# A change to a kernel

A Trainium2 kernel in Tile for eight cores. Each change is traced through the code before it is run; then its result is given, and at the end why.

## The inputs

From the reference program:

~~~python
kernel_name = 'mk_audio_tower_d1_tok_audfeat512_r4_164f15'
~~~

The reference program's inputs, by name, type and shape, before any split over the cores:

~~~text
x: bfloat16 [64, 512, 128]
L0_tok_W0: bfloat16 [128, 1024]
L0_tok_b0: bfloat16 [128]
L0_tok_pos0: bfloat16 [1, 127, 128]
L0_tok_W1: bfloat16 [128, 2048]
L0_tok_b1: bfloat16 [128]
L0_tok_pos1: bfloat16 [1, 63, 128]
L0_tok_W2: bfloat16 [128, 4096]
L0_tok_b2: bfloat16 [128]
L0_tok_pos2: bfloat16 [1, 31, 128]
L0_tok_scale_emb: bfloat16 [3, 128]
L0_attn_W_qkv: bfloat16 [128, 1536]
L0_attn_W_out: bfloat16 [512, 128]
L0_attn_b_out: bfloat16 [128]
L0_ffn_gate_w: bfloat16 [8, 128]
L0_ffn_gate_b: bfloat16 [8]
L0_ffn_sw1: bfloat16 [2, 512, 128]
L0_ffn_sb1: bfloat16 [2, 512]
L0_ffn_sw2: bfloat16 [2, 128, 512]
L0_ffn_sb2: bfloat16 [2, 128]
L0_ffn_rw1: bfloat16 [8, 512, 128]
L0_ffn_rb1: bfloat16 [8, 512]
L0_ffn_rw2: bfloat16 [8, 128, 512]
L0_ffn_rb2: bfloat16 [8, 128]
~~~

## The kernel

This version passes the check below.

~~~python
import numpy as np
import concourse.tile as tile
from concourse import mybir, bass
AX = ("core_a", "core_b", "hbm")
BF = mybir.dt.bfloat16
F32 = mybir.dt.float32
H16 = mybir.dt.float16
ALU = mybir.AluOpType
ACT = mybir.ActivationFunctionType
X = mybir.AxisListType.X
NT = 221
G = 4
GC = 2 * NT
SEG = [(0, 127, 4, 8), (127, 63, 8, 16), (190, 31, 16, 32)]
def input_shard_spec():
    return {"x": (AX, None, None)}
def kernel(tc, ins, outs):
    nc = tc.nc
    out = outs[0]
    PS = bass.MemoryType.PSUM
    from contextlib import ExitStack
    es = ExitStack()
    with es:
        cp = es.enter_context(tc.tile_pool(name="const", bufs=1))
        wk = es.enter_context(tc.tile_pool(name="work", bufs=2))
        zp = es.enter_context(tc.tile_pool(name="zp", bufs=4, space=PS))
        mp = es.enter_context(tc.tile_pool(name="mp", bufs=3, space=PS))
        rp = es.enter_context(tc.tile_pool(name="rp", bufs=1, space=PS))
        ident = nc.inline_tensor(np.eye(128, dtype=np.float32), name="ident_np")
        idb = cp.tile([128, 128], BF, name="idb")
        nc.gpsimd.dma_start(idb[:], ident[:])
        idh = cp.tile([128, 128], H16, name="idh")
        nc.vector.tensor_copy(idh[:], idb[:])
        mhalf = cp.tile([128, 4], F32, name="mhalf")
        nc.vector.memset(mhalf[:], -0.5)
        ones1 = cp.tile([1, 128], BF, name="ones1")
        nc.vector.memset(ones1[:], 1.0)
        xT = cp.tile([128, 1, 4096], BF, name="xT")
        WT = [cp.tile([128, 8 * 2 ** i, 128], BF, name=f"WT{i}") for i in range(3)]
        xf = ins["x"].rearrange("b t f -> (b t) f")
        nc.sync.dma_start_transpose(xT[:, :, 0:2048], xf[0:2048, :])
        for i in range(3):
            nc.sync.dma_start_transpose(WT[i][:], ins[f"L0_tok_W{i}"][:, :])
        xv = xT[:].rearrange("p o (b t) -> p (o b) t", t=512)
        posT = cp.tile([128, NT], F32, name="posT")
        for i, (o, n, s, T) in enumerate(SEG):
            pt = cp.tile([128, 128], BF, name=f"pt{i}")
            nc.gpsimd.dma_start(pt[:n, :], ins[f"L0_tok_pos{i}"][0, :, :])
            bs = cp.tile([128, 2], BF, name=f"bs{i}")
            nc.gpsimd.dma_start(bs[:, 0:1], ins[f"L0_tok_b{i}"][:].rearrange("(d o) -> d o", o=1))
            nc.gpsimd.dma_start(bs[:, 1:2], ins["L0_tok_scale_emb"][i, :].rearrange("(d o) -> d o", o=1))
            ps = mp.tile([128, 512], BF, name="mm")
            nc.tensor.transpose(ps[:, :n], pt[:n, :], idb[:n, :n])
            bsum = wk.tile([128, 1], F32, name="bsum")
            nc.vector.tensor_tensor(bsum[:], bs[:, 0:1], bs[:, 1:2], op=ALU.add)
            nc.vector.tensor_scalar(posT[:, o:o + n], ps[:, :n], bsum[:], None, op0=ALU.add)
        wqkv = cp.tile([128, 1536], BF, name="wqkv")
        nc.gpsimd.dma_start(wqkv[:], ins["L0_attn_W_qkv"][:, :])
        hT = cp.tile([128, 8, 256], H16, name="hT")
        nc.vector.memset(hT[:, :, NT:], 0.0)
        hTok = cp.tile([128, 8, 2, 128], H16, name="hTok")
        h2 = cp.tile([128, 8, 2, 128], F32, name="h2")
        fin = cp.tile([128, 8, 256], BF, name="fin")
        W1T = cp.tile([128, 10, 512], BF, name="W1T")
        W2T = cp.tile([128, 4, 10, 128], BF, name="W2T")
        b1T = cp.tile([128, 40], F32, name="b1T")
        gwT = cp.tile([128, 8], BF, name="gwT")
        gb = cp.tile([128, 8], BF, name="gb")
        sb2 = cp.tile([2, 128], BF, name="sb2")
        ones2 = cp.tile([2, 128], BF, name="ones2")
        rb2 = cp.tile([8, 128], BF, name="rb2")
        def load_ffn():
            nc.sync.dma_start_transpose(W1T[:, 0:2, :].rearrange("p e f -> p (e f)").unsqueeze(1), ins["L0_ffn_sw1"].rearrange("e f d -> (e f) d"))
            nc.sync.dma_start_transpose(W1T[:, 2:10, :].rearrange("p e f -> p (e f)").unsqueeze(1), ins["L0_ffn_rw1"].rearrange("e f d -> (e f) d"))
            nc.sync.dma_start_transpose(W2T[:, :, 0:2, :].rearrange("p c e d -> p c (e d)"), ins["L0_ffn_sw2"].rearrange("e d f -> (e d) f"))
            nc.sync.dma_start_transpose(W2T[:, :, 2:10, :].rearrange("p c e d -> p c (e d)"), ins["L0_ffn_rw2"].rearrange("e d f -> (e d) f"))
            b1n = cp.tile([40, 128], BF, name="b1n")
            nc.scalar.dma_start(b1n[0:8, :], ins["L0_ffn_sb1"].rearrange("e (c p) -> (e c) p", p=128))
            nc.scalar.dma_start(b1n[8:40, :], ins["L0_ffn_rb1"].rearrange("e (c p) -> (e c) p", p=128))
            ps = mp.tile([128, 512], BF, name="mm")
            nc.tensor.transpose(ps[:, :40], b1n[:], idb[:40, :40])
            nc.vector.tensor_copy(b1T[:], ps[:, :40])
            gwn = cp.tile([8, 128], BF, name="gwn")
            nc.scalar.dma_start(gwn[:], ins["L0_ffn_gate_w"][:, :])
            ps = mp.tile([128, 512], BF, name="mm")
            nc.tensor.transpose(ps[:, :8], gwn[:], idb[:8, :8])
            nc.vector.tensor_copy(gwT[:], ps[:, :8])
            nc.scalar.dma_start(gb[:], ins["L0_ffn_gate_b"].rearrange("(o d) -> o d", o=1).to_broadcast([128, 8]))
            nc.scalar.dma_start(sb2[:], ins["L0_ffn_sb2"][:, :])
            nc.vector.memset(ones2[:], 1.0)
            nc.scalar.dma_start(rb2[:], ins["L0_ffn_rb2"][:, :])
        def embed(H, step=4):
            for i, (o, n, s, T) in enumerate(SEG):
                ps = mp.tile([128, 512], F32, name="mm")
                for t in range(T):
                    nc.tensor.matmul(ps[:, :4 * n].rearrange("p (b n) -> p b n", b=4), WT[i][:, t, :],
                                     xv[:, 4 * H:4 * H + 4, t:t + s * (n - 1) + 1:s], start=t == 0, stop=t == T - 1)
                    if t % step == step - 1 and t < T - 1:
                        yield
                for g in range(2):
                    ov = hT[:, 4 * H + 2 * g:4 * H + 2 * g + 2, o:o + n]
                    iv = ps[:, 2 * g * n:2 * (g + 1) * n].rearrange("p (b n) -> p b n", b=2)
                    pv = posT[:, o:o + n].unsqueeze(1).to_broadcast([128, 2, n])
                    nc.vector.tensor_tensor(ov, iv, pv, op=ALU.add)
                yield
        def layernorm(src, dst, tag, n=4):
            st = wk.tile([128, 4, 6], F32, name="st" + tag)
            mv = wk.tile([128, 4, 2], F32, name="mv" + tag)
            for c in range(n):
                nc.vector.bn_stats(st[:, c, :], src[:, c, :])
            for c in range(n):
                nc.vector.bn_aggr(mv[:, c, :], st[:, c, :])
            rs = wk.tile([128, 4], F32, name="rs" + tag)
            nc.gpsimd.tensor_scalar(rs[:, :n], mv[:, :n, 1], 1e-5, None, op0=ALU.add)
            nc.gpsimd.tensor_tensor(rs[:, :n], rs[:, :n], mhalf[:, :n], op=ALU.pow)
            yield
            for c in range(n):
                nc.vector.tensor_scalar(dst[:, c, :], src[:, c, :], mv[:, c, 0:1], rs[:, c:c + 1], op0=ALU.subtract, op1=ALU.mult)
        def run(*gens):
            gens = [list_steps(x) for x in gens]
            pos = [0.0] * len(gens)
            live = [True] * len(gens)
            while any(live):
                k = min((i for i in range(len(gens)) if live[i]), key=lambda i: pos[i])
                try:
                    if len(gens[k]) > 2:
                        with tc.high_priority(offset=gens[k][2]):
                            next(gens[k][0])
                    else:
                        next(gens[k][0])
                    pos[k] += 1.0 / gens[k][1]
                except StopIteration:
                    live[k] = False
        def list_steps(x):
            return x
        def take(it, n):
            for _ in range(n):
                try:
                    yield next(it)
                except StopIteration:
                    return
        run((embed(0, 99), 3))
        wout = cp.tile([128, 4, 128], BF, name="wout")
        nc.gpsimd.dma_start(wout[:], ins["L0_attn_W_out"].rearrange("(c p) d -> p c d", p=128))
        bout = cp.tile([128, 128], BF, name="bout")
        nc.gpsimd.dma_start(bout[:], ins["L0_attn_b_out"].rearrange("(o d) -> o d", o=1).to_broadcast([128, 128]))
        NA = 4
        Abuf = [cp.tile([128, 8, 256], H16, name=f"A{i}") for i in range(NA)]
        for a in Abuf:
            nc.vector.memset(a[:], 0.0)
        k8 = np.arange(1, 9, dtype=np.float32)
        invk_np = nc.inline_tensor(np.tile(1.0 / k8, (128, 4)).astype(np.float32), name="invk_np")
        invk = cp.tile([128, 32], F32, name="invk")
        nc.gpsimd.dma_start(invk[:], invk_np[:])
        rst_np = nc.inline_tensor(np.tile((np.arange(8) != 0).astype(np.float32), (128, 4)), name="rst_np")
        rst = cp.tile([128, 32], F32, name="rst")
        nc.gpsimd.dma_start(rst[:], rst_np[:])
        def const(name, arr, dt):
            t = cp.tile(list(arr.shape), dt, name=name)
            src = nc.inline_tensor(np.ascontiguousarray(arr.astype(np.float32)), name=name + "_np")
            nc.gpsimd.dma_start(t[:], src[:])
            return t
        r128 = np.arange(128)
        tri = const("tri", r128[:, None] < r128[None, :], H16)
        iota16 = const("iota16", np.tile(np.arange(1, 17), (128, 1)), F32)
        hmask = const("hmask", -1.0 * ((r128[:, None] // 16) == (np.arange(512)[None, :] // 64)).reshape(128, 4, 128), F32)
        k16 = np.arange(16)
        invk16 = const("invk16", np.tile(1.0 / (k16 + 1), (128, 1)), F32)
        rst16 = const("rst16", np.tile(k16 != 0, (128, 1)), F32)
        ones128 = cp.tile([128, 128], H16, name="ones128")
        nc.vector.memset(ones128[:], 1.0)
        errA = cp.tile([128, 8, 16], F32, name="errA")
        errS = cp.tile([128, 8], F32, name="errS")
        c8b = [cp.tile([128, 2, 8, 8], F32, name=f"c8_{i}") for i in range(2)]
        ntb = [cp.tile([128, 2, 8], F32, name=f"nt_{i}") for i in range(2)]
        smb = [cp.tile([128, 2, 8], F32, name=f"sm8_{i}") for i in range(2)]
        Pzb = [cp.tile([128, 2, 4, 64], H16, name=f"Pz_{i}") for i in range(2)]
        for i in range(2):
            nc.gpsimd.memset(c8b[i][:], 0.0)
            nc.gpsimd.memset(ntb[i][:], -1.0)
            nc.gpsimd.memset(smb[i][:], 0.0)
            nc.gpsimd.memset(Pzb[i][:], 0.0)
        ebase = cp.tile([128, 32], F32, name="ebase")
        nc.gpsimd.memset(ebase[:], float(np.e))
        qkv = {}
        OTs = {}
        ATd = {}
        IM = (128, NT - 128)
        xnTs = {}
        lastT = [None]
        def tk(t, b0, nb):
            return t[:, b0:b0 + nb].rearrange("p b c d -> p (b c) d")
        def preA(g):
            hg = tk(hTok, 2 * g, 2)
            hTf = hT[:, 2 * g:2 * g + 2].rearrange("p b t -> p (b t)")
            if g == 0:
                pt = mp.tile([128, 512], H16, name="mm")
                for c in range(4):
                    nc.tensor.transpose(pt[:, c * 128:(c + 1) * 128], hTf[:, c * 128:(c + 1) * 128], idh[:])
                nc.scalar.copy(hg.rearrange("p c d -> p (c d)"), pt[:])
            else:
                nc.sync.dma_start_transpose(hg, hTf)
            yield
            xn = wk.tile([128, 4, 128], H16, name="xn")
            yield from layernorm(hg, xn[:], "1")
            nc.gpsimd.tensor_tensor(tk(h2, 2 * g, 2), hg, bout[:].unsqueeze(1).to_broadcast([128, 4, 128]), op=ALU.add)
            xnT = wk.tile([128, 512], H16, name="xnT")
            xnTs[g] = xnT
            if g == 0:
                pt = mp.tile([128, 512], H16, name="mm")
                for c in range(4):
                    nc.tensor.transpose(pt[:, c * 128:(c + 1) * 128], xn[:, c, :], idh[:])
                nc.scalar.copy(xnT[:], pt[:])
            else:
                for c in range(4):
                    lastT[0] = nc.sync.dma_start_transpose(xnT[:, c * 128:(c + 1) * 128].unsqueeze(1), xn[:, c, :])
            yield
        def preB(g):
            xnT = xnTs[g]
            qk = wk.tile([128, 8, GC], H16, name="qk")
            v = wk.tile([128, 2, 2, 512], H16, name="v")
            qkv[g] = (qk, v)
            work = [("q", c, 0) for c in (0, 4, 1, 5, 2, 6, 3, 7)] + [("v", b, jc) for b in range(2) for jc in range(2)]
            for i in range(0, 12, 2):
                for kind, c, jc in work[i:i + 2]:
                    ps = mp.tile([128, 512], F32, name="mm")
                    if kind == "q":
                        nc.tensor.matmul(ps[:, :GC].rearrange("p (b n) -> p b n", b=2), wqkv[:, c * 128:(c + 1) * 128], xnT[:].rearrange("p (b t) -> p b t", b=2)[:, :, :NT], start=True, stop=True)
                        nc.scalar.activation(qk[:, c, :], ps[:, :GC], ACT.Copy, scale=0.125 if c < 4 else 1.0)
                    else:
                        nc.tensor.matmul(ps[:IM[jc], :], xnT[:, c * 256 + jc * 128:c * 256 + jc * 128 + IM[jc]], wqkv[:, 1024:1536], start=True, stop=True)
                        nc.scalar.activation(v[:IM[jc], c, jc, :], ps[:IM[jc], :], ACT.Copy)
                yield
        def s1all():
            zs = {}
            def zmm(q):
                B, r = divmod(q, 4)
                it, quad = divmod(r, 2)
                g, b = divmod(B, 2)
                qk = qkv[g][0]
                im = IM[it]
                z = [zp.tile([128, 512], F32, name="z") for _ in range(2)]
                zs[q] = z
                for hp in range(2):
                    for par in range(2):
                        c = quad * 2 + hp
                        nc.tensor.matmul(z[par][:im, hp * NT:(hp + 1) * NT],
                                         qk[par * 64:par * 64 + 64, c, b * NT + it * 128:b * NT + it * 128 + im],
                                         qk[par * 64:par * 64 + 64, 4 + c, b * NT:(b + 1) * NT], start=True, stop=True)
            zmm(0)
            for q in range(32):
                B, r = divmod(q, 4)
                it, quad = divmod(r, 2)
                im = IM[it]
                A = Abuf[(2 * B + it) % NA]
                c8 = c8b[B % 2]
                nt = ntb[B % 2]
                sm8 = smb[B % 2]
                z = zs.pop(q)
                if q < 31:
                    zmm(q + 1)
                for par in range(2):
                    for hp in range(2):
                        nc.vector.max(c8[:im, it, quad * 4 + hp * 2 + par, :], z[par][:im, hp * NT:(hp + 1) * NT])
                q4 = slice(quad * 4, quad * 4 + 4)
                cs = wk.tile([128, 4, 8], F32, name="cs")
                csf = cs[:im].rearrange("p a b -> p (a b)")
                nc.vector.tensor_tensor_scan(csf, rst[:im], c8[:im, it, q4, :].rearrange("p a b -> p (a b)"), 0.0, op0=ALU.mult, op1=ALU.add)
                nc.vector.scalar_tensor_tensor(csf, csf, -1.0, invk[:im], op0=ALU.add, op1=ALU.mult)
                nc.vector.tensor_reduce(nt[:im, it, q4], cs[:im], axis=X, op=ALU.max, negate=True)
                yield
                for par in range(2):
                    for hp in range(2):
                        hh = quad * 4 + hp * 2 + par
                        nc.scalar.activation(A[:im, hh, :NT], z[par][:im, hp * NT:(hp + 1) * NT], ACT.Relu, bias=nt[:im, it, hh:hh + 1], accum_out=sm8[:im, it, hh:hh + 1])
                if quad == 1:
                    AT = wk.tile([128, 16, 128], H16, name="AT", bufs=4)
                    ir = 128 if it == 0 else 96
                    nc.sync.dma_start_transpose(AT[:, :, :ir], A[:ir].rearrange("p h j -> p (h j)"))
                    ATd.setdefault(B, []).append(AT)
                yield
        def s2(B):
            g, b = divmod(B, 2)
            qk, v = qkv[g]
            A2 = [Abuf[(2 * B + it) % NA] for it in range(2)]
            c8 = c8b[B % 2]
            nt = ntb[B % 2]
            Pz = Pzb[B % 2]
            fl = wk.tile([128, 2, 8], H16, name="fl")
            nc.vector.tensor_scalar(fl[:], smb[B % 2][:], 1.0001, None, op0=ALU.is_gt)
            pr_ = rp.tile([128, 512], F32, name="mm")
            nc.tensor.matmul(pr_[:, 0:8], tri[:], fl[:, 0, :], start=True, stop=True)
            nc.tensor.matmul(pr_[:, 8:16], tri[:], fl[:, 1, :], start=True, stop=False)
            nc.tensor.matmul(pr_[:, 8:16], ones128[:], fl[:, 0, :], start=False, stop=True)
            yield
            sid = errA[:, B]
            nc.vector.scalar_tensor_tensor(sid, pr_[:, 0:16], 1.0, fl[:].rearrange("p a b -> p (a b)"), op0=ALU.add, op1=ALU.mult)
            diag = Pz[:].rearrange("p i b x -> p (i b) x")
            dg = bass.AP(diag.tensor, diag.offset, [diag.ap[0], [64, 8], [48, 2], [1, 16]])
            Pc = wk.tile([128, 16, 16], H16, name="Pc")
            nc.vector.tensor_tensor(Pc[:], iota16[:].unsqueeze(1).to_broadcast([128, 16, 16]), sid.unsqueeze(2).to_broadcast([128, 16, 16]), op=ALU.is_equal)
            nc.gpsimd.tensor_copy(dg, Pc[:].rearrange("p (a b) x -> p a b x", b=2))
            yield
            pT = rp.tile([128, 512], H16, name="mm")
            for it in range(2):
                nc.tensor.transpose(pT[:, it * 128:(it + 1) * 128], Pc[:, it * 8:(it + 1) * 8, :].rearrange("p h x -> p (h x)"), idh[:])
            yield
            PT = wk.tile([128, 256], H16, name="PT")
            nc.scalar.copy(PT[:], pT[:, :256])
            R = rp.tile([128, 512], F32, name="mm")
            for it in range(2):
                for par in range(2):
                    for blk in range(4):
                        nc.tensor.matmul(R[blk * 32:blk * 32 + 32, :NT], Pz[:IM[it], it, blk, par * 32:par * 32 + 32], A2[it][:IM[it], blk * 2 + par, :NT],
                                         start=(it == 0 and par == 0), stop=(it == 1 and par == 1), skip_group_check=True, tile_position=(0, blk * 32))
            yield
            c16 = wk.tile([128, 16], F32, name="c16")
            z2 = wk.tile([128, NT], F32, name="z2")
            nc.vector.max(c16[:, 0:8], R[:, :NT])
            nc.vector.match_replace(z2[:], c16[:, 0:8], R[:, :NT], -1e30)
            nc.vector.max(c16[:, 8:16], z2[:])
            yield
            cs2 = wk.tile([128, 16], F32, name="cs2")
            nc.vector.tensor_tensor_scan(cs2[:], rst16[:], c16[:], 0.0, op0=ALU.mult, op1=ALU.add)
            nc.vector.scalar_tensor_tensor(cs2[:], cs2[:], -1.0, invk16[:], op0=ALU.add, op1=ALU.mult)
            delta = wk.tile([128, 1], F32, name="delta")
            nc.vector.tensor_reduce(delta[:], cs2[:], axis=X, op=ALU.max)
            nc.vector.tensor_scalar(delta[:], delta[:], 0.0, None, op0=ALU.max)
            nc.gpsimd.tensor_tensor(errS[:, B:B + 1], c16[:, 15:16], delta[:], op=ALU.subtract)
            Rm = wk.tile([128, 256], H16, name="Rm")
            nc.vector.tensor_scalar(Rm[:, :NT], R[:, :NT], delta[:], None, op0=ALU.min)
            yield
            pR = rp.tile([128, 512], H16, name="mm")
            for jc in range(2):
                nc.tensor.transpose(pR[:IM[jc], jc * 128:(jc + 1) * 128], Rm[:, jc * 128:jc * 128 + IM[jc]], idh[:])
            yield
            RT = wk.tile([128, 256], H16, name="RT")
            nc.scalar.copy(RT[:, :128], pR[:, :128])
            nc.scalar.copy(RT[:IM[1], 128:], pR[:IM[1], 128:256])
            yield
            pO = rp.tile([128, 512], F32, name="mm")
            for jc in range(2):
                for blk in range(4):
                    nc.tensor.matmul(pO[blk * 32:blk * 32 + 32, :128], RT[:IM[jc], jc * 128 + blk * 32:jc * 128 + blk * 32 + 32], v[:IM[jc], b, jc, blk * 128:(blk + 1) * 128],
                                     start=jc == 0, stop=jc == 1, skip_group_check=True, tile_position=(0, blk * 32))
            yield
            Ou = wk.tile([128, 128], F32, name="Ou")
            nc.scalar.copy(Ou[:], pO[:, :128])
            Oc = wk.tile([128, 4, 128], H16, name="Oc")
            nc.gpsimd.tensor_tensor(Oc[:], Ou[:].unsqueeze(1).to_broadcast([128, 4, 128]), hmask[:], op=ALU.mult)
            yield
            ATs = ATd[B]
            OT = wk.tile([128, 4, NT], H16, name="OT")
            for p2 in range(2):
                ps = mp.tile([128, 512], F32, name="mm")
                for pp in range(2):
                    pr = p2 * 2 + pp
                    nc.tensor.matmul(ps[:, pp * NT:(pp + 1) * NT], Oc[:, pr, :], PT[:, :NT], start=True, stop=False, skip_group_check=True)
                    for it in range(2):
                        im = IM[it]
                        for jc in range(2):
                            jn = IM[jc]
                            for par in range(2):
                                h = pr * 2 + par
                                nc.tensor.matmul(ps[par * 64:par * 64 + 64, pp * NT + it * 128:pp * NT + it * 128 + im],
                                                 v[:jn, b, jc, h * 64:(h + 1) * 64], ATs[it][:jn, h * 2 + jc, :im],
                                                 start=False, stop=jc == 1, skip_group_check=True)
                yield
                nc.vector.tensor_copy(OT[:, p2 * 2:p2 * 2 + 2, :], ps[:, :2 * NT].rearrange("p (a n) -> p a n", a=2))
            ps = mp.tile([128, 512], F32, name="mm")
            outproj(ps, OT)
            yield
            for c in range(2):
                nc.vector.tensor_tensor(h2[:IM[c], B, c], ps[:IM[c], c * 128:(c + 1) * 128], h2[:IM[c], B, c], op=ALU.add)
        def outproj(ps, OT):
            for c in range(2):
                for k in range(4):
                    nc.tensor.matmul(ps[:IM[c], c * 128:(c + 1) * 128], OT[:, k, c * 128:c * 128 + IM[c]], wout[:, k, :], start=k == 0, stop=k == 3)
        heads = {}
        def head(key, src, nb):
            nC = 2 * nb
            xn = wk.tile([128, 4, 128], H16, name="xn2")
            yield from layernorm(src, xn[:], "2", nC)
            yield
            pt = mp.tile([128, 512], H16, name="mm")
            for c in range(nC):
                nc.tensor.transpose(pt[:, c * 128:(c + 1) * 128], xn[:, c, :], idh[:])
            yield
            xT2 = wk.tile([128, 512], H16, name="xT2")
            nc.vector.tensor_copy(xT2[:, :nC * 128], pt[:, :nC * 128])
            yield
            pg = mp.tile([128, 512], F32, name="mm")
            for c in range(nC):
                nc.tensor.matmul(pg[:, c * 8:(c + 1) * 8], xT2[:, c * 128:(c + 1) * 128], gwT[:], start=True, stop=True)
            yield
            lg = wk.tile([128, nC, 8], F32, name="lg" + str(nb))
            nc.vector.tensor_tensor(lg[:], pg[:, :nC * 8].rearrange("p (c e) -> p c e", e=8), gb[:].unsqueeze(1).to_broadcast([128, nC, 8]), op=ALU.add)
            m8 = wk.tile([128, nC, 8], F32, name="m8" + str(nb))
            for c in range(nC):
                nc.vector.max(m8[:, c, :], lg[:, c, :])
            ex = wk.tile([128, nC, 8], F32, name="ex" + str(nb))
            nc.vector.tensor_tensor(ex[:], lg[:], m8[:, :, 0:1].to_broadcast([128, nC, 8]), op=ALU.subtract)
            nc.scalar.activation(ex[:], ex[:], ACT.Tanh, scale=0.5)
            yield
            den = wk.tile([128, nC, 8], F32, name="den" + str(nb))
            nc.vector.tensor_scalar(den[:], ex[:], -1.0, 1.0, op0=ALU.mult, op1=ALU.add)
            nc.vector.reciprocal(den[:], den[:])
            nc.vector.scalar_tensor_tensor(ex[:], ex[:], 1.0, den[:], op0=ALU.add, op1=ALU.mult)
            sm = wk.tile([128, nC], F32, name="sm" + str(nb))
            nc.vector.tensor_reduce(sm[:], ex[:], axis=X, op=ALU.add)
            nc.vector.reciprocal(sm[:], sm[:])
            mk = wk.tile([128, nC, 8], F32, name="mk" + str(nb))
            nc.vector.tensor_tensor(mk[:], lg[:], m8[:, :, 1:2].to_broadcast([128, nC, 8]), op=ALU.is_ge)
            nc.vector.tensor_tensor(ex[:], ex[:], mk[:], op=ALU.mult)
            cwt = wk.tile([128, nC, 8], F32, name="cwt" + str(nb))
            nc.vector.tensor_tensor(cwt[:], ex[:], sm[:].unsqueeze(2).to_broadcast([128, nC, 8]), op=ALU.mult)
            cwb = wk.tile([128, nC, 8], BF, name="cwb" + str(nb))
            nc.vector.tensor_copy(cwb[:], cwt[:])
            yield
            pcw = mp.tile([128, 512], BF, name="mm")
            for c in range(nC):
                nc.tensor.transpose(pcw[:8, c * 128:(c + 1) * 128], cwb[:, c, :], idb[:])
            yield
            cwT = wk.tile([8, 512], BF, name="cwT")
            nc.vector.tensor_copy(cwT[:, :nC * 128], pcw[:8, :nC * 128])
            heads[key] = (xT2, cwt, cwT)
            yield
        def body(key, h2g, fing, nb, wide=False):
            xT2, cwt, cwT = heads[key]
            nC = 2 * nb
            xv2 = xT2[:, :nb * 256].rearrange("p (b t) -> p b t", b=nb)[:, :, :NT]
            acc = wk.tile([128, 4, 128], F32, name="acc")
            hrs = {}
            pend = []
            def w1(e, half):
                if half == 0:
                    hrs[e] = wk.tile([128, 4, GC], H16, name="hr", bufs=3)
                hr = hrs[e]
                for c in (2 * half, 2 * half + 1):
                    ps = (zp if wide else mp).tile([128, 512], F32, name="z" if wide else "mm")
                    nc.tensor.matmul(ps[:, :nb * NT].rearrange("p (b n) -> p b n", b=nb), W1T[:, e, c * 128:(c + 1) * 128], xv2, start=True, stop=True)
                    nc.scalar.activation(hr[:, c, :nb * NT], ps[:, :nb * NT], ACT.Gelu, bias=b1T[:, e * 4 + c:e * 4 + c + 1])
            def w2(ps, es_, cs):
                for c in cs:
                    cm = IM[c % 2]
                    o = ps[:cm, c * 128:(c + 1) * 128]
                    first = True
                    if es_[0] == 0:
                        nc.tensor.matmul(o, ones2[:, :cm], sb2[:], start=True, stop=False)
                        nc.tensor.matmul(o, cwT[:, c * 128:c * 128 + cm], rb2[:], start=False, stop=False)
                        first = False
                    for ee in es_:
                        for k in range(4):
                            nc.tensor.matmul(o, hrs[ee][:, k, c // 2 * NT + c % 2 * 128:c // 2 * NT + c % 2 * 128 + cm], W2T[:, k, ee, :], start=first, stop=(ee == es_[-1] and k == 3))
                            first = False
            def comb(ps, e):
                if e == 1:
                    pv = ps[:].rearrange("p (b c d) -> p b c d", c=2, d=128)
                    av = acc[:].rearrange("p (b c) d -> p b c d", c=2)
                    hv = h2g.rearrange("p (b c) d -> p b c d", c=2)
                    for c in range(2):
                        nc.vector.tensor_tensor(av[:IM[c], :nb, c], pv[:IM[c], :nb, c], hv[:IM[c], :, c], op=ALU.add)
                else:
                    for c in range(nC):
                        cm = IM[c % 2]
                        dst = acc[:cm, c, :] if e < 9 else fing[:cm, c // 2, c % 2 * 128:c % 2 * 128 + 128]
                        nc.vector.scalar_tensor_tensor(dst, ps[:cm, c * 128:(c + 1) * 128], cwt[:cm, c, e - 2:e - 1], acc[:cm, c, :], op0=ALU.mult, op1=ALU.add)
            ps = None
            for e in range(11):
                if ps is not None:
                    comb(ps, e - 2)
                    ps = None
                if e < 10:
                    w1(e, 0)
                    yield
                    w1(e, 1)
                if e >= 2:
                    ps = mp.tile([128, 512], F32, name="mm")
                    w2(ps, [0, 1] if e == 2 else [e - 1], range(nC))
                yield
            comb(ps, 9)
        nc.gpsimd.memset(fin[:, :, 128:], 0.0)
        run((preA(0), 3))
        run((preB(0), 7))
        nc.sync.dma_start_transpose(xT[:, :, 2048:], xf[2048:, :])
        E1 = embed(1)
        def drain(gen):
            for _ in gen:
                pass
        def slow():
            invf = wk.tile([128, 224], F32, name="invf", bufs=1)
            inv_np = nc.inline_tensor(np.tile(1.0 / np.arange(1, 225), (128, 1)).astype(np.float32), name="invf_np")
            nc.sync.dma_start(invf[:], inv_np[:])
            with tc.For_i(0, G, 1) as gi:
                hg = hTok[:, bass.ds(gi * 2, 2)].rearrange("p b c d -> p (b c) d")
                h2g = h2[:, bass.ds(gi * 2, 2)].rearrange("p b c d -> p (b c) d")
                fing = fin[:, bass.ds(gi * 2, 2)]
                xn = wk.tile([128, 4, 128], H16, name="xn")
                drain(layernorm(hg, xn[:], "1"))
                nc.gpsimd.tensor_tensor(h2g, hg, bout[:].unsqueeze(1).to_broadcast([128, 4, 128]), op=ALU.add)
                xnT = wk.tile([128, 512], H16, name="xnT")
                pt = mp.tile([128, 512], H16, name="mm")
                for c in range(4):
                    nc.tensor.transpose(pt[:, c * 128:(c + 1) * 128], xn[:, c, :], idh[:])
                nc.scalar.copy(xnT[:], pt[:])
                xnTs["s"] = xnT
                drain(preB("s"))
                qk, v = qkv["s"]
                for b in range(2):
                    OT = wk.tile([128, 4, NT], H16, name="OT")
                    ATs = []
                    for it in range(2):
                        im = IM[it]
                        zc = wk.tile([128, 8, 256], F32, name="zc", tag="every")
                        cf = wk.tile([128, 8, 256], F32, name="cf", tag="every")
                        zz = []
                        for quad in range(2):
                            z = [zp.tile([128, 512], F32, name="z") for _ in range(2)]
                            zz.append(z)
                            for hp in range(2):
                                for par in range(2):
                                    c = quad * 2 + hp
                                    nc.tensor.matmul(z[par][:im, hp * NT:(hp + 1) * NT],
                                                     qk[par * 64:par * 64 + 64, c, b * NT + it * 128:b * NT + it * 128 + im],
                                                     qk[par * 64:par * 64 + 64, 4 + c, b * NT:(b + 1) * NT], start=True, stop=True)
                            for hp in range(2):
                                for par in range(2):
                                    nc.scalar.copy(zc[:im, quad * 4 + hp * 2 + par, :NT], z[par][:im, hp * NT:(hp + 1) * NT])
                        with tc.For_i(0, 28, 1) as r:
                            for h in range(8):
                                m = wk.tile([128, 8], F32, name="m8s")
                                nc.vector.max(m[:im], zc[:im, h, :NT])
                                nc.vector.match_replace(zc[:im, h, :NT], m[:im], zc[:im, h, :NT], -1e30)
                                nc.vector.tensor_copy(cf[:im, h, bass.ds(r * 8, 8)], m[:im])
                        ntf = wk.tile([128, 8], F32, name="ntf")
                        for h in range(8):
                            nc.vector.tensor_tensor_scan(cf[:im, h, :224], ones128[:im, 0:1].to_broadcast([im, 224]), cf[:im, h, :224], 0.0, op0=ALU.mult, op1=ALU.add)
                            nc.vector.scalar_tensor_tensor(cf[:im, h, :224], cf[:im, h, :224], -1.0, invf[:im], op0=ALU.add, op1=ALU.mult)
                        nc.vector.tensor_reduce(ntf[:im], cf[:im, :, :224], axis=X, op=ALU.max, negate=True)
                        A = Abuf[it]
                        for h in range(8):
                            nc.scalar.activation(A[:im, h, :NT], zz[h // 4][h % 2][:im, (h % 4) // 2 * NT:((h % 4) // 2 + 1) * NT], ACT.Relu, bias=ntf[:im, h:h + 1])
                        AT = wk.tile([128, 16, 128], H16, name="AT", bufs=4)
                        ATs.append(AT)
                        for q in range(4):
                            pt = mp.tile([128, 512], H16, name="mm")
                            for j in range(4):
                                hj = q * 4 + j
                                nc.tensor.transpose(pt[:, j * 128:j * 128 + im], A[:im, hj // 2, hj % 2 * 128:hj % 2 * 128 + 128], idh[:im, :im])
                            nc.vector.tensor_copy(AT[:, q * 4:q * 4 + 4, :im], pt[:].rearrange("p (a i) -> p a i", a=4)[:, :, :im])
                    for p2 in range(2):
                        ps = mp.tile([128, 512], F32, name="mm")
                        for pp in range(2):
                            pr = p2 * 2 + pp
                            for it in range(2):
                                im = IM[it]
                                for jc in range(2):
                                    jn = IM[jc]
                                    for par in range(2):
                                        h = pr * 2 + par
                                        nc.tensor.matmul(ps[par * 64:par * 64 + 64, pp * NT + it * 128:pp * NT + it * 128 + im],
                                                         v[:jn, b, jc, h * 64:(h + 1) * 64], ATs[it][:jn, h * 2 + jc, :im],
                                                         start=jc == 0, stop=jc == 1, skip_group_check=True)
                        nc.vector.tensor_copy(OT[:, p2 * 2:p2 * 2 + 2, :], ps[:, :2 * NT].rearrange("p (a n) -> p a n", a=2))
                    ps = mp.tile([128, 512], F32, name="mm")
                    outproj(ps, OT)
                    for c in range(2):
                        nc.vector.tensor_tensor(h2g[:IM[c], 2 * b + c], ps[:IM[c], c * 128:(c + 1) * 128], h2g[:IM[c], 2 * b + c], op=ALU.add)
                drain(head("s", h2g, 2))
                drain(body("s", h2g, fing, 2, True))
        if True:
            S1 = s1all()
            U = [(0, 2), (2, 2), (4, 2), (6, 1), (7, 1)]
            F = {}
            def hd(u):
                b0, nb = U[u]
                yield from head(u, tk(h2, b0, nb), nb)
                F[u] = body(u, tk(h2, b0, nb), fin[:, b0:b0 + nb], nb, u >= 3)
            def chain(*gens):
                for x in gens:
                    yield from x() if callable(x) else x
            for k in range(9):
                jobs = []
                if k < 8:
                    jobs.append((take(S1, 8), 8))
                if k >= 1:
                    jobs.append((s2(k - 1), 15))
                if k == 0:
                    def late():
                        for _ in range(4):
                            yield
                        yield from preA(1)
                    jobs.append((late(), 7))
                if k <= 1:
                    jobs.append((take(E1, 7 + 99 * k), 7))
                if k % 2 == 0 and 2 <= k <= 4:
                    jobs.append((preA((k + 2) // 2), 3))
                if k % 2 == 1 and k < 7:
                    jobs.append((preB((k + 1) // 2), 9))
                if k in (3, 5, 7):
                    f = (k - 3) // 2
                    jobs.append((chain(hd(f), lambda f=f: take(F[f], 8 if k == 7 else 5)), 17 if k == 7 else 14))
                if k in (4, 6):
                    jobs.append((take(F[(k - 4) // 2], 11), 11))
                if k in (5, 7):
                    jobs.append((F[(k - 5) // 2], 7))
                if k == 8:
                    jobs.append((F[2], 14))
                    jobs.append((chain(hd(3), lambda: take(F[3], 3)), 14))
                run(*jobs)
                if k == 0:
                    with tc.issue_after(lastT[0].ins):
                        load_ffn()
            run((hd(4), 9), (F[3], 18))
            run((F[4], 21))
        eb = wk.tile([128, 2], F32, name="eb")
        nc.vector.tensor_reduce(eb[:, 0:1], errA[:].rearrange("p a b -> p (a b)"), axis=X, op=ALU.max)
        nc.vector.tensor_scalar(eb[:, 0:1], eb[:, 0:1], 16.5, None, op0=ALU.is_gt)
        nc.vector.tensor_reduce(eb[:, 1:2], errS[:], axis=X, op=ALU.max)
        ebh = wk.tile([128, 1], H16, name="ebh")
        nc.vector.scalar_tensor_tensor(ebh[:], eb[:, 1:2], 0.0, eb[:, 0:1], op0=ALU.is_gt, op1=ALU.max)
        pe_ = mp.tile([128, 512], F32, name="mm")
        nc.tensor.matmul(pe_[:, 0:1], ones128[:], ebh[:], start=True, stop=True)
        nc.vector.tensor_copy(fin[96:128, 7, 128:129], pe_[96:128, 0:1])
        ov = out.rearrange("(r b) t d -> r (b t) d", r=8)
        def publish(u):
            b0, nb = U[u]
            every = wk.tile([128, 8, nb * 256], BF, name=f"every{nb}", tag="every")
            with tc.collective(replica_groups=[list(range(8))], shared_outs=[every[:]], sems=1) as cc:
                inc = cc.remote_dma_broadcast_einops(every[:], fin[:, b0:b0 + nb].rearrange("p b f -> p (b f)"), remote_sem=cc.sems[0], repeat="R p f -> S p R f")
                cc.wait_inc(cc.sems[0], inc, acquire=[every[:]])
            for c in range(2 * nb):
                cm = IM[c % 2]
                r0 = (b0 + c // 2) * NT + c % 2 * 128
                nc.sync.dma_start(ov[:, r0:r0 + cm, :].rearrange("r p d -> p r d"), every[:cm, :, c * 128:(c + 1) * 128])
            return every
        for u in range(len(U)):
            every = publish(u)
        fmax = wk.tile([128, 1], F32, name="fmax")
        nc.vector.tensor_reduce(fmax[96:128], every[96:128, :, 128], axis=X, op=ALU.max)
        ei = wk.tile([128, 1], mybir.dt.int32, name="ei")
        nc.vector.tensor_copy(ei[96:128], fmax[96:128])
        flag = nc.values_load(ei[96:97, 0:1], min_val=0, max_val=128)
        with tc.If(flag > 0):
            slow()
            for u in range(len(U)):
                publish(u)
~~~

## The check

Each version is built for the chip and then run in the instruction-level simulator with its race detector on. The run must end, and the outputs must be finite and agree with the reference within bounds. A version can fail by a data race, a semaphore race, a deadlock, NaN or inf, wrong values, a read of memory that it has not written, or a refusal by the build. The simulator fills memory that was never written with NaN and refuses most reads of bytes that still belong to an earlier tile. Tile gives a tile its slot at its first write; tiles of one tag take their slots in the order in which the code first writes them, while other ready work may be reordered; a deadlock over slots is found when the kernel is built.

## Change 1, to the kernel above

~~~diff
--- before.py
+++ after.py
@@ -23,8 +23,8 @@
     with es:
         cp = es.enter_context(tc.tile_pool(name="const", bufs=1))
         wk = es.enter_context(tc.tile_pool(name="work", bufs=2))
-        zp = es.enter_context(tc.tile_pool(name="zp", bufs=4, space=PS))
-        mp = es.enter_context(tc.tile_pool(name="mp", bufs=3, space=PS))
+        zp = es.enter_context(tc.tile_pool(name="zp", bufs=3, space=PS))
+        mp = es.enter_context(tc.tile_pool(name="mp", bufs=4, space=PS))
         rp = es.enter_context(tc.tile_pool(name="rp", bufs=1, space=PS))
         ident = nc.inline_tensor(np.eye(128, dtype=np.float32), name="ident_np")
         idb = cp.tile([128, 128], BF, name="idb")
~~~

### Trace

1. The diff has one hunk with two lines. `zp` (tag "z", PSUM) goes from 4 to 3 slots. `mp` (tag "mm", PSUM) goes from 3 to 4 slots. `rp` stays at 1. No shape, index, semaphore or instruction is changed.

2. PSUM space. Each `[128, 512]` F32 tile takes 2048 bytes per partition, one bank; the H16 and BF tiles are padded to a bank. The total is 3 + 4 + 1 = 8 banks, the same as 4 + 3 + 1, and the Trainium skill's PSUM page gives 8 banks per partition. Space closes.

3. `mp` with 4 slots. Every "mm" holder that fitted in 3 slots also fits in 4. Two live tiles still sit in different banks, and each accumulation group stays in its own tile. This closes.

4. `zp` in `s1all`. `zmm(0)` makes z0 and z1, which take slots 0 and 1. At q=0, `zmm(q + 1)` makes z2 and z3. z2 takes slot 2, and z3 has no free slot.
Does z0's release depend on z3? z0 is read by `nc.vector.max(c8...)` and by the Relu activation with `bias=nt[:im, it, hh:hh + 1]`. `nt` comes from `c8` of q=0, filled from z0 and z1 only. Nothing there needs z2 or z3, so the Relu of q=0 can run, z0 is released, and z3 gets its slot.
In a middle trip, q=15, two tiles of q=15 and one of q=16 are live, and the other tile of q=16 waits for a Relu of q=15, which needs only q=15's pair. At q=31 there is no new `zmm`. The effect is lost overlap and no cycle.

5. The matmul order inside `zmm` is z[0] hp=0, z[1] hp=0, z[0] hp=1, z[1] hp=1. Could a blocked z[1] hold up something that frees its slot? The freeing instructions are VectorE and ScalarE work on an older, fully written pair. They do not wait for these matmuls. This closes.

6. `zp` in `body(..., wide=True)`. For each `c`, `w1` makes one tile, writes it with one matmul, and reads it with one Gelu activation. Each is released by its own Gelu. In the fast path this is used for u=3 and 4, started at k=8, after `S1` has given its 8 * 8 = 64 yields (32 trips of 2). Three slots suffice.

7. `zp` in `slow()`. The block is under `tc.If(flag > 0)`, but its instructions are traced and scheduled in every build.
First trip, b=0, it=0, quad=0: `z = [zp.tile(...) for _ in range(2)]`, `zz.append(z)`; call these a and b. Quad=1 makes c and d, also appended to `zz`. In both quads `nc.scalar.copy(zc[:im, quad * 4 + hp * 2 + par, :NT], ...)` reads the tiles. The last reader of each is later: `nc.scalar.activation(A[:im, h, :NT], zz[h // 4][h % 2]...)`, with `bias=ntf[:im, h:h + 1]`.
How many are live together? Tiles a and b are held until the Relus of h=0..3, and c and d until h=4..7. Four are live, with three slots.

8. Could a or b be released before d is first written? The Relu for h=0 needs `ntf`. That is written by the single instruction `nc.vector.tensor_reduce(ntf[:im], cf[:im, :, :224], ...)`, which reads `cf` for all 8 heads. Heads 5 and 7 of `cf` come from `zc[:im, 5]` and `zc[:im, 7]` through the `tc.For_i(0, 28, 1)` loop. Those rows are filled by copies from quad 1, par 1, which is tile d.
The chain is: d's first matmul waits for a slot; a slot needs the release of a, b or c; each release needs a Relu; the Relu needs `ntf`; `ntf` needs `cf`; `cf` needs `zc`; and `zc` needs d. The cycle is closed.
The inner loop lies in this chain, between the matmuls into d and the Relus.

9. Could an earlier "z" tile's slot help? All earlier ones can be released, but that yields only three slots in total, taken by a, b and c. Reordering other ready work cannot break a cycle of true dependencies. The same shape repeats for it=1 and b=1.

10. Remaining place in `slow()`: `drain(body("s", h2g, fing, 2, True))` uses "z" one tile at a time and would be fine, but it lies after the blocked code.

11. Weighing. The fast path only loses overlap with three "z" slots. The slow path keeps four "z" tiles live across a reduction that depends on all four, so the fourth can never get its slot. This is certain on every schedule and does not depend on `flag`, because slots are given out when the kernel is built. The forecast is a deadlock over slots of tag "z", found by the build.

Verdict before the run: it deadlocks (chance of passing: 3 in 100).

### Result

The version deadlocked.

~~~text
concourse.bass_interp.DeadlockException: Deadlock detected!
Tile z_4122 (needed by I-4124, InstMatmult from kernel.py::523) is waiting for a slot of tag 'z' (without tag= or offset=, a tile's tag is its name) of pool 'zp' (bufs=3); all of that tag's slots are held by z_4111, z_4112, z_4121.
If the tiles on a line above must be live at the same time, raise bufs= for their tag or give some of them another tag.
Core 0, ins I-4126, InstMatmult from kernel.py::523 deadlocked waiting for instruction I-4124, InstMatmult from kernel.py::523 to start in instruction I-4126
Core 0, ins I-4128, InstTensorCopy from kernel.py::528 deadlocked waiting for instruction I-4124, InstMatmult from kernel.py::523 to complete in instruction I-4128
Core 0, ins I-4128, InstTensorCopy from kernel.py::528 deadlocked waiting for instruction I-4126, InstMatmult from kernel.py::523 to complete in instruction I-4128
Core 0, ins I-4130, InstTensorCopy from kernel.py::528 deadlocked waiting for instruction I-4128, InstTensorCopy from kernel.py::528 to start in instruction I-4130
Core 0, ins I-4131, BassTileLoopBlock from kernel.py::529 deadlocked waiting for instruction I-4130, InstTensorCopy from kernel.py::528 to complete in instruction I-4131
Core 0, ins I-4131, BassTileLoopBlock from kernel.py::529 deadlocked waiting for instruction I-4128, InstTensorCopy from kernel.py::528 to complete in instruction I-4131
Core 0, ins I-4176, InstTensorScalarPtr from kernel.py::537 deadlocked waiting for instruction I-4146, InstTensorCopy from kernel.py::534 to complete in instruction I-4176
Core 0, ins I-4177, InstTensorScalarPtr from kernel.py::538 deadlocked waiting for instruction I-4146, InstTensorCopy from kernel.py::534 to complete in instruction I-4177
Core 0, ins I-4177, InstTensorScalarPtr from kernels/kernel.
~~~

## Trying a fix

Steps 7 and 8 found this fault. In pool `zp` (bufs=3), z_4111, z_4112 and z_4121 are their tiles a, b and c; z_4122 is d, wanted by matmul I-4124. I-4131 is likely the 28-trip loop. A repair must lend `slow()` banks outside tag "z".

~~~diff
--- before.py
+++ after.py
@@ -516,5 +516,5 @@
                         zz = []
                         for quad in range(2):
-                            z = [zp.tile([128, 512], F32, name="z") for _ in range(2)]
+                            z = [(mp if quad else zp).tile([128, 512], F32, name="mm" if quad else "z") for _ in range(2)]
                             zz.append(z)
                             for hp in range(2):
~~~

Quad 0 holds two of three "z" slots and quad 1 two of four "mm" slots until the Relus. No "mm" tile is first written between those matmuls and the Relus, and earlier ones drain without them. The total stays at 8 banks. The remaining risk is a second slot wait in the fast path, where three "z" slots now serve `s1all`; step 4 finds no cycle there, so a pass is very likely. Chance of passing: 94 in 100.

The patched version passed the check.

The pass confirms that the build finds slots on every traced path, but not the values of the `tc.If(flag > 0)` arm, since nothing printed shows it taken; the patched version was not run on a chip. The patch cures the fault and gives up two free "mm" banks until the Relus. "A repair must lend `slow()` banks outside tag "z"" is false: recomputing each pair from `qk` after `ntf` would also serve.

## Why change 1 failed

The deciding rule is the message's own: tiles that must be live together need that many slots of their tag. In the kernel that passed first, `bufs=4` on `zp` gave `slow()` exactly four slots for the four tiles that `zz` keeps across the reduction into `ntf`.

On a chip. The build stops while the instructions are being ordered, so no program exists and nothing reaches a chip.

The trace in hindsight. Steps 7 and 8 decided it, and they hold: four live tiles against three slots, and a release that depends on `ntf` over all heads. Recounted: 3 + 4 + 1 = 8 banks; heads 5 and 7 from quad 1, par 1; 32 trips of 2 yields = 64. One detail of step 6 is false: of the two bodies only that of u=3 starts at k=8, while that of u=4 starts after the loop over `k`, in `run((F[4], 21))`. Its conclusion is unchanged. The patched version leaves `s1all` and `body` alone and passed, which bears out steps 4 to 6 on three "z" slots in the fast path.

To carry over. When a PSUM pool loses a slot, count the tiles of its tag live together on every traced path, including arms such as `tc.If(flag > 0)`, and follow each tile to its last reader to see whether that reader depends on a tile still waiting for a slot.
